# A change to a kernel

A Trainium2 kernel in Tile for eight cores. Each change is traced through the code before it is run; then its result is given, and at the end why.

## The inputs

From the reference program:

~~~python
kernel_name = 'mk_seq_preln_d1_jaxref_r4_01d07f'
~~~

The reference program's inputs, by name, type and shape, before any split over the cores:

~~~text
L0_attn_x: bfloat16 [16, 512, 256]
L0_attn_W_in: bfloat16 [768, 256]
L0_attn_W_out: bfloat16 [256, 384]
L0_attn_A_log: bfloat16 [384, 8]
L0_attn_B: bfloat16 [384, 8]
L0_attn_C: bfloat16 [384, 8]
L0_attn_ln_in_g: bfloat16 [256]
L0_attn_ln_in_b: bfloat16 [256]
L0_attn_ln_out_g: bfloat16 [256]
L0_attn_ln_out_b: bfloat16 [256]
L0_ffn_w1: bfloat16 [8, 1024, 256]
L0_ffn_w2: bfloat16 [8, 256, 512]
L0_ffn_router_w: bfloat16 [8, 256]
~~~

## The kernel

This version passes the check below.

~~~python
from concourse import mybir
import concourse.bass as bass
from concourse.dve_ops import TENSOR_MUL_SAT
from concourse.libnrt import PhysicalAddress
from concourse.replica_groups import get_dma_mask_from_physical, logical_to_physical_core_id
F32 = mybir.dt.float32
BF = mybir.dt.bfloat16
FH = mybir.dt.float16
U16 = mybir.dt.uint16
I32 = mybir.dt.int32
OP = mybir.AluOpType
AF = mybir.ActivationFunctionType
AX = mybir.AxisListType
D = 256
DI = 384
NG = 24
YS = 64.0
EPS = 1e-5
LN001 = -4.605170185988091
LN09 = -0.10536051565782628
TANH5 = 0.9999092042625951
def input_shard_spec():
    return {"L0_attn_x": (("core_a", "core_b", "hbm"), None, None)}
def kernel(tc, ins, outs):
    nc = tc.nc
    v, s, g, t = nc.vector, nc.scalar, nc.gpsimd, nc.tensor
    out = outs[0]
    x_d = ins["L0_attn_x"][:, :, :].flatten_outer_dims()
    with (
        tc.sbuf_pool(name="cst", bufs=1) as cp,
        tc.sbuf_pool(name="wrk", bufs=2) as wp,
        tc.sbuf_pool(name="wr1", bufs=1) as w1p,
        tc.psum_pool(name="ps", bufs=1) as pp,
    ):
        fctx = tc.sbuf_pool(name="front", bufs=1)
        fp = fctx.__enter__()
        keep = ("big", "every", "x2", "xb", "z2", "pos", "pw", "cnt0", "cnt1", "cnt2", "cnt3", "ixs0", "ixs1", "ixs2", "ixs3", "idb", "idh", "fin", "woutT", "gof",
                "rwT", "jr", "jm", "neghalf", "tri", "ones", "sel16", "e256", "rmp")
        def ct(shape, dt, name):
            return (cp if name in keep else fp).tile(shape, dt, name=name, tag=name)
        x = ct([128, 8, D], BF, "x")
        xv = x_d.rearrange("(c j) d -> c j d", j=8)
        nc.sync.dma_start(x[:, 0:4, :], xv[:, 0:4, :])
        nc.sync.dma_start(x[:, 4:8, :], xv[:, 4:8, :])
        winT = ct([128, 2, 768], BF, "winT")
        nc.sync.dma_start_transpose(winT[:], ins["L0_attn_W_in"][:, :])
        woutT = ct([128, 3, D], BF, "woutT")
        nc.sync.dma_start_transpose(woutT[:], ins["L0_attn_W_out"][:, :])
        big = ct([128, 5, 8192], FH, "big")
        w1v = [big[:, q, :].bitcast(BF).rearrange("p (e k f) -> p e k f", e=4, k=2) for q in (0, 2)]
        w2T = big[:, 4, :].bitcast(BF).rearrange("p (e m d) -> p e m d", e=8, m=4)
        for e in range(8):
            nc.sync.dma_start_transpose(w1v[e // 4][:, e % 4, :, :], ins["L0_ffn_w1"][e])
            nc.sync.dma_start_transpose(w2T[:, e, :, :], ins["L0_ffn_w2"][e])
        every = ct([128, 4, 8, 512], BF, "every")
        evf = every[:].rearrange("p q r f -> p (q r f)")
        def yv(q, a, n):
            return big[:, q, a : a + n]
        par = ct([16, 3, NG, 8], BF, "par")
        for i, n in enumerate(("L0_attn_A_log", "L0_attn_B", "L0_attn_C")):
            s.dma_start(par[:, i, :, :], ins[n][:, :].rearrange("(g p) d -> p g d", p=16))
        gb = ct([128, 2, 2], BF, "gb")
        for i, n in enumerate(("L0_attn_ln_in_g", "L0_attn_ln_in_b")):
            s.dma_start(gb[:, i, :], ins[n][:].rearrange("(k p) -> p k", p=128))
        rw = ct([8, D], BF, "rw")
        s.dma_start(rw[:], ins["L0_ffn_router_w"][:, :])
        gob = ct([128, 2, D], BF, "gob")
        for i, n in enumerate(("L0_attn_ln_out_g", "L0_attn_ln_out_b")):
            s.dma_start(gob[:, i, :], ins[n][:].unsqueeze(0).to_broadcast([128, D]))
        ramp = ct([128, 128], F32, "ramp")
        g.iota(ramp[:], [[1, 128]], base=0, channel_multiplier=-1, allow_small_or_imprecise_dtypes=True)
        idh = ct([128, 128], FH, "idh")
        v.tensor_scalar(idh[:], ramp[:], 0.0, None, OP.is_equal)
        idb = ct([128, 128], BF, "idb")
        v.tensor_scalar(idb[:], ramp[:], 0.0, None, OP.is_equal)
        neghalf = ct([128, 8], F32, "neghalf")
        v.memset(neghalf[:], -0.5)
        gbf = ct([128, 2, 2], F32, "gbf")
        v.tensor_copy(gbf[:], gb[:])
        st1 = ct([128, 8, 6], F32, "st1")
        mv1 = ct([128, 8, 2], F32, "mv1")
        vv = ct([128, 8], F32, "vv")
        r1 = ct([128, 8], F32, "r1")
        nm1 = ct([128, 8], F32, "nm1")
        for j in range(8):
            v.bn_stats(st1[:, j, :], x[:, j, :])
            v.bn_aggr(mv1[:, j, :], st1[:, j, :])
            if j % 4 == 3:
                hs = slice(j - 3, j + 1)
                v.tensor_scalar(vv[:, hs], mv1[:, hs, 1], 1.0 + EPS, EPS * EPS, OP.mult, OP.add)
                g.tensor_tensor(r1[:, hs], vv[:, hs], neghalf[:, hs], OP.pow)
                v.scalar_tensor_tensor(nm1[:, hs], mv1[:, hs, 0], -1.0, r1[:, hs], OP.mult, OP.mult)
        xh = yv(3, 6144, 2048).rearrange("p (j d) -> p j d", j=8)
        for j in range(8):
            if j % 2:
                s.activation(xh[:, j, :], x[:, j, :], AF.Identity, scale=r1[:, j : j + 1], bias=nm1[:, j : j + 1])
            else:
                v.tensor_scalar(xh[:, j, :], x[:, j, :], r1[:, j : j + 1], nm1[:, j : j + 1], OP.mult, OP.add)
        xnT = yv(1, 6144, 2048).rearrange("p (k j c) -> p k j c", k=2, j=8)
        for h in range(2):
            for k in range(2):
                pT = pp.tile([128, 4, 128], FH, name="pT", tag="dy"[(h + k) % 2])
                for jj4 in range(4):
                    t.transpose(pT[:, jj4, :], xh[:, 4 * h + jj4, k * 128 : (k + 1) * 128], idh[:])
                o = xnT[:, k, 4 * h : 4 * h + 4, :]
                if h == 0:
                    s.activation(o, pT[:], AF.Identity, scale=gbf[:, 0, k : k + 1], bias=gbf[:, 1, k : k + 1])
                else:
                    v.tensor_scalar(o, pT[:], gbf[:, 0, k : k + 1], gbf[:, 1, k : k + 1], OP.mult, OP.add)
        r3 = ramp[:].rearrange("q (a b) -> q a b", b=16)
        eq = ct([128, 8, 16], F32, "eq")
        v.tensor_scalar(eq[:], r3, 0.0, None, OP.is_equal)
        dlt = ct([128, 16], F32, "dlt")
        v.tensor_reduce(dlt[:], eq[:].rearrange("q a b -> q b a"), AX.X, OP.add)
        jm = ct([128, 8], F32, "jm")
        v.tensor_reduce(jm[:], eq[:], AX.X, OP.add)
        jr = ct([128, 8], F32, "jr")
        g.iota(jr[:], [[1, 8]], base=0, channel_multiplier=0, allow_small_or_imprecise_dtypes=True)
        jj = ct([128, 8], F32, "jj")
        jcol = ct([128, 1], F32, "jcol")
        v.tensor_tensor(jj[:], jm[:], jr[:], OP.mult)
        v.tensor_reduce(jcol[:], jj[:], AX.X, OP.add)
        sg = ct([128, 8], F32, "sg")
        v.memset(sg[:], 1.0)
        v.memset(sg[:, 1::2], -1.0)
        ram2 = ct([128, 15, 16], F32, "ram2")
        g.iota(ram2[:], [[-16, 15], [1, 16]], base=112, channel_multiplier=-1, allow_small_or_imprecise_dtypes=True)
        eqr = ct([128, 15, 16], FH, "eqr")
        v.tensor_scalar(eqr[:], ram2[:], 0.0, None, OP.is_equal)
        sgp = ct([128, 1], F32, "sgp")
        v.tensor_tensor(jj[:], jm[:], sg[:], OP.mult)
        v.tensor_reduce(sgp[:], jj[:], AX.X, OP.add)
        m7 = ct([128, 1], F32, "m7")
        v.tensor_scalar(m7[:], jcol[:], -1.0, 7.0, OP.mult, OP.add)
        jp1 = ct([128, 8], F32, "jp1")
        v.tensor_scalar(jp1[:], jr[:], 1.0, None, OP.add)
        tri = ct([128, 128], BF, "tri")
        v.tensor_scalar(tri[:], ramp[:], 0.0, None, OP.is_gt)
        ones = ct([128, 128], BF, "ones")
        v.memset(ones[:], 1.0)
        sel16 = ct([128, 128], F32, "sel16")
        v.tensor_copy(sel16[:].rearrange("c (a b) -> c a b", b=16), dlt[:].unsqueeze(1).to_broadcast([128, 8, 16]))
        e256 = ct([128, 8], F32, "e256")
        v.tensor_scalar(e256[:], jr[:], 256.0, -1.0, OP.mult, OP.add)
        rmp = ct([128, 256], FH, "rmp")
        g.iota(rmp[:], [[1, 256]], base=0, channel_multiplier=0, allow_small_or_imprecise_dtypes=True)
        sel = ct([16, 128], BF, "sel")
        v.tensor_copy(sel[:].rearrange("p (j q) -> p j q", q=16), idb[0:16, 0:16].unsqueeze(1).to_broadcast([16, 8, 16]))
        pA = pp.tile([128, 512], F32, name="pA", tag="g0")
        pB = pp.tile([128, 512], F32, name="pB", tag="g1")
        pf = par[:].rearrange("p i g d -> p (i g d)")
        t.matmul(pA[:, 0:384], sel[:], pf[:, 0:384], start=True, stop=True)
        t.matmul(pB[:, 0:192], sel[:], pf[:, 384:576], start=True, stop=True)
        lnd = ct([128, NG, 8], F32, "lnd")
        v.tensor_scalar(lnd[:].rearrange("q g d -> q (g d)"), pA[:, 0:192], LN001, 0.0, OP.max, OP.min)
        v.tensor_scalar(lnd[:], lnd[:], LN09, None, OP.add)
        bw = ct([128, NG, 8], F32, "bw")
        wv = ct([128, NG, 8], F32, "wv")
        s.activation(bw[:].rearrange("q g d -> q (g d)"), pA[:, 192:384], AF.Copy, scale=0.1 * YS)
        v.tensor_tensor(wv[:].rearrange("q g d -> q (g d)"), bw[:].rearrange("q g d -> q (g d)"), pB[:, 0:192], OP.mult)
        def dmul(eng, dst, vals, msk):
            return eng.tensor_tensor(
                dst.rearrange("q g (a p) -> q (g a) p", p=16),
                vals[:].rearrange("q g a -> q (g a)").unsqueeze(2).to_broadcast([128, NG * 8, 16]),
                msk[:].unsqueeze(1).to_broadcast([128, NG * 8, 16]),
                OP.mult,
            )
        dltL = ct([128, 16], F32, "dltL")
        v.tensor_scalar(dltL[:], dlt[:], sgp[:], -1.0, OP.mult, OP.mult)
        eL = ct([128, NG, 8], F32, "eL")
        s.activation(eL[:], lnd[:], AF.Exp, scale=m7[:])
        Lm = yv(1, 0, 3072).rearrange("p (g c) -> p g c", g=NG)
        dmul(g, Lm, eL, dltL)
        tmp = ct([128, NG, 8], F32, "tmp")
        lnds = ct([128, NG], F32, "lnds")
        wds = ct([128, NG], F32, "wds")
        jmb = jm[:].unsqueeze(1).to_broadcast([128, NG, 8])
        v.tensor_tensor(tmp[:], lnd[:], jmb, OP.mult)
        v.tensor_reduce(lnds[:], tmp[:], AX.X, OP.add)
        v.tensor_tensor(tmp[:], wv[:], jmb, OP.mult)
        v.tensor_reduce(wds[:], tmp[:], AX.X, OP.add)
        e3 = ct([128, NG, 8], F32, "e3")
        v.tensor_tensor(e3[:], lnds[:].unsqueeze(2).to_broadcast([128, NG, 8]), jp1[:].unsqueeze(1).to_broadcast([128, NG, 8]), OP.mult)
        s.activation(e3[:], e3[:], AF.Exp)
        d8 = ct([128, NG], F32, "d8")
        v.tensor_copy(d8[:], e3[:, :, 7])
        D8 = evf[:, 0:3072].bitcast(FH).rearrange("p (g c) -> p g c", g=NG)
        s.activation(D8, d8[:].unsqueeze(2).to_broadcast([128, NG, 128]), AF.Copy)
        v.memset(D8.rearrange("q g (b c) -> q g b c", b=2)[:, :, :, 0], 0.0)
        v.tensor_tensor(e3[:], e3[:], wds[:].unsqueeze(2).to_broadcast([128, NG, 8]), OP.mult)
        sgn = ct([128, 8], F32, "sgn")
        v.tensor_scalar(sgn[:], sg[:], -1.0, None, OP.mult)
        v.tensor_tensor(e3[:], e3[:], sgn[:].unsqueeze(1).to_broadcast([128, NG, 8]), OP.mult)
        W3 = yv(1, 3072, 3072).rearrange("p (g c) -> p g c", g=NG)
        w3_ins = dmul(g, W3, e3, dlt)
        ek = ct([128, NG, 8], F32, "ek")
        s.activation(ek[:], lnd[:], AF.Exp, scale=jcol[:])
        v.tensor_tensor(ek[:], ek[:], wv[:], OP.mult)
        kv = ct([128, NG], F32, "kv")
        v.tensor_reduce(kv[:], ek[:], AX.X, OP.add)
        kf = ct([128, NG], FH, "kf")
        v.tensor_scalar(kf[:], kv[:], sgp[:], None, OP.mult)
        pk = pp.tile([128, 8, NG], F32, name="pk", tag="u1")
        for a in range(8):
            t.matmul(pk[:, a, :], eqr[:, 7 - a : 15 - a, :].rearrange("q a b -> q (a b)"), kf[:], start=True, stop=True)
        kv2 = ct([128, NG, 8], F32, "kv2")
        v.tensor_copy(kv2[:].rearrange("q g a -> q a g"), pk[:])
        Km = yv(3, 0, 3072).rearrange("p (g c) -> p g c", g=NG)
        dmul(v, Km, kv2, dlt)
        om = ct([128, NG, 8], F32, "om")
        edec = ct([128, NG, 8], F32, "edec")
        s.activation(edec[:], lnd[:], AF.Exp)
        warm = ct([128, 1], F32, "warm")
        s.activation(warm[:], edec[:, 0, 0:1], AF.Silu)
        ab = ct([128, NG, 8], F32, "ab")
        s.activation(ab[:], bw[:], AF.Abs)
        aw = ct([128, NG, 8], F32, "aw")
        s.activation(aw[:], wv[:], AF.Abs)
        sc = ct([128, NG], F32, "sc")
        mn = ct([128, NG], F32, "mn")
        fl = ct([128, NG, 9], BF, "fl")
        bad = ct([1, 1], I32, "bad")
        def check_clips():
            g.tensor_scalar(om[:], edec[:], -YS, YS, OP.mult, OP.add)
            g.tensor_tensor(ab[:], ab[:], om[:], OP.subtract)
            g.tensor_scalar(fl[:, :, 0:8], ab[:], 0.0, None, OP.is_gt)
            v.tensor_reduce(sc[:], aw[:], AX.X, OP.add)
            v.tensor_reduce(mn[:], om[:], AX.X, OP.min)
            g.tensor_tensor(sc[:], sc[:], mn[:], OP.subtract)
            g.tensor_scalar(fl[:, :, 8], sc[:], 0.0, None, OP.is_gt)
            pfl = pp.tile([1, 216], F32, name="pfl", tag="d")
            t.matmul(pfl[:], ones[:, 0:1], fl[:].rearrange("q g d -> q (g d)"), start=True, stop=True)
            cntb = ct([1, 1], F32, "cntb")
            v.tensor_reduce(cntb[:], pfl[:], AX.X, OP.add)
            v.tensor_scalar(bad[:], cntb[:], 1.0, None, OP.min)
        pR = pp.tile([128, 2, 8], BF, name="pR", tag="u0")
        rwT = ct([128, 2, 8], BF, "rwT")
        for k in range(2):
            t.transpose(pR[:, k, :], rw[:, k * 128 : (k + 1) * 128], idb[0:8, 0:8])
        v.tensor_copy(rwT[:], pR[:])
        gof = ct([128, D], F32, "gof")
        v.tensor_copy(gof[:], gob[:, 0, :])
        X = evf[:, 6144:9216].bitcast(FH).rearrange("p (g j c) -> p g j c", g=NG, j=8)
        T = evf[:, 9216:12288].bitcast(FH).rearrange("p (g j c) -> p g j c", g=NG, j=8)
        xT = yv(3, 3072, 3072).rearrange("p (g c) -> p g c", g=NG)
        Z = ct([128, 8, NG, 16], FH, "Z")
        def inproj(blk):
            gs = slice(8 * blk, 8 * blk + 8)
            for off in (0, 384):
                for hj in range(2):
                    ps = pp.tile([128, 4, 128], F32, name="ps", tag="%s%d" % ("gu"[off // 384], hj))
                    for i in range(4):
                        for k in range(2):
                            t.matmul(
                                ps[:, i, :], xnT[:, k, 4 * hj + i, :],
                                winT[:, k, off + 128 * blk : off + 128 * blk + 128], start=(k == 0), stop=(k == 1),
                            )
                    i_ = ps[:].rearrange("c j (g p) -> c g j p", p=16)
                    if off == 0:
                        v.tensor_scalar(X[:, gs, 4 * hj : 4 * hj + 4, :], i_, 5.0, -5.0, OP.min, OP.max)
                    else:
                        s.activation(T[:, gs, 4 * hj : 4 * hj + 4, :], i_, AF.Tanh)
            Tf = T[:, gs].rearrange("c g j p -> c (g j p)")
            v.tensor_scalar(Tf, Tf, TANH5, -TANH5, OP.min, OP.max)
            pT2 = pp.tile([128, 8, 128], FH, name="pT2", tag="d")
            for gg in range(8):
                t.transpose(pT2[:, gg, :], X[:, 8 * blk + gg, :, :].rearrange("c j p -> c (j p)"), idh[:])
            s.activation(xT[:, gs, :], pT2[:], AF.Copy)
        def ssm(q):
            pu = pp.tile([128, 512], F32, name="pu", tag="a%d" % (q % 2))
            for gg in range(4):
                gi = q * 4 + gg
                t.matmul(pu[:, gg * 128 : gg * 128 + 128], Lm[:, gi, :], xT[:, gi, :], start=True, stop=True)
            S = wp.tile([128, 513], FH, name="S", tag="S")
            v.tensor_tensor_scan(
                S[:, 1:513], D8[:, q * 4 : q * 4 + 4, :].rearrange("q g c -> q (g c)"), pu[:], 0.0, OP.mult, OP.add,
            )
            v.memset(S[:, 0:512].rearrange("q (a c) -> q a c", c=64)[:, :, 0], 0.0)
            py = pp.tile([128, 512], F32, name="py", tag=("y", "u1")[q % 2])
            for gg in range(4):
                gi = q * 4 + gg
                t.matmul(py[:, gg * 128 : gg * 128 + 128], xT[:, gi, :], Km[:, gi, :], start=True, stop=False)
                t.matmul(py[:, gg * 128 : gg * 128 + 128], S[:, gg * 128 : gg * 128 + 128], W3[:, gi, :], start=False, stop=True)
            v.tensor_tensor(
                Z[:, :, q * 4 : q * 4 + 4, :].rearrange("c j g p -> c g j p"),
                py[:].rearrange("c (g j p) -> c g j p", g=4, j=8), T[:, q * 4 : q * 4 + 4, :, :], OP.mult,
            )
        def stepwise():
            xs = yv(1, 0, 6144).rearrange("p (j g b c) -> p j g b c", j=8, g=6, b=2)[0:16]
            dec = ct([16, NG, 8], F32, "dec")
            v.tensor_scalar(dec[:], edec[0:16], -1.0, None, OP.mult)
            b01 = ct([16, NG, 8], F32, "b01")
            v.tensor_scalar(b01[:], par[:, 1], 0.1, None, OP.mult)
            cf = ct([16, NG, 8], F32, "cf")
            v.tensor_copy(cf[:], par[:, 2])
            hst = ct([16, 6, 2, 8], F32, "hst")
            inc = ct([16, 6, 2, 8], F32, "inc")
            yst = ct([16, 6, 2], F32, "yst")
            for gq in range(4):
                gs = slice(6 * gq, 6 * gq + 6)
                for j in range(8):
                    nc.sync.dma_start(out=xs[:, j].rearrange("p g b c -> p g (b c)"), in_=xT[16 * j : 16 * j + 16, gs, :])
                v.memset(hst[:], 0.0)
                def over_b(w):
                    return w[:, gs, :].unsqueeze(2).to_broadcast([16, 6, 2, 8])
                with tc.For_i(0, 64, 1) as i:
                    with tc.For_i(0, 8, 1) as j:
                        xj = xs[:, bass.ds(j, 1), :, :, bass.ds(i, 1)].rearrange("p o g b q -> p (o g) b q")
                        v.tensor_tensor(inc[:], xj.to_broadcast([16, 6, 2, 8]), over_b(b01), OP.mult)
                        v.tensor_tensor(hst[:], hst[:], over_b(dec), OP.mult)
                        v.tensor_tensor(hst[:], hst[:], inc[:], OP.add)
                        v.tensor_scalar(hst[:], hst[:], 5.0, -5.0, OP.min, OP.max)
                        v.tensor_tensor(inc[:], hst[:], over_b(cf), OP.mult)
                        v.tensor_reduce(yst[:], inc[:], AX.X, OP.add)
                        v.tensor_scalar(yst[:], yst[:], 5.0, -5.0, OP.min, OP.max)
                        v.tensor_scalar(xj, yst[:].unsqueeze(3), YS, None, OP.mult)
                for j in range(8):
                    nc.sync.dma_start(out=xT[16 * j : 16 * j + 16, gs, :], in_=xs[:, j].rearrange("p g b c -> p g (b c)"))
            for q in range(6):
                pyt = pp.tile([128, 4, 128], FH, name="pyt", tag="y")
                for gg in range(4):
                    t.transpose(pyt[:, gg, :], xT[:, 4 * q + gg, :], idh[:])
                v.tensor_tensor(
                    Z[:, :, q * 4 : q * 4 + 4, :].rearrange("c j g p -> c g j p"),
                    pyt[:].rearrange("c g (j p) -> c g j p", p=16), T[:, q * 4 : q * 4 + 4, :, :], OP.mult,
                )
        inproj(0)
        inproj(1)
        ssm(0)
        ssm(1)
        inproj(2)
        for q in range(2, 6):
            ssm(q)
        with tc.issue_after(w3_ins.ins if hasattr(w3_ins, "ins") else w3_ins):
            check_clips()
        flag = nc.values_load(
            bad[0:1, 0:1], min_val=0, max_val=1, skip_runtime_bounds_check_because="a count clamped to 1",
        )
        with tc.If(flag > 0):
            stepwise()
        xb = ct([128, 8, D], F32, "xb")
        with tc.issue_after(w3_ins.ins if hasattr(w3_ins, "ins") else w3_ins):
            g.tensor_tensor(xb[:], x[:], gob[:, 1, :].unsqueeze(1).to_broadcast([128, 8, D]), OP.add)
            for a, b in ((12288, 16384), (3072, 6144)):
                g.memset(evf[:, a:b], 0.0)
        x2 = xb
        z2 = ct([128, 8, D], FH, "z2")
        pos = ct([128, 8, 8], F32, "pos")
        pw = ct([128, 8, 2], F32, "pw")
        cnt = [ct([1, 8], I32, "cnt%d" % h) for h in range(4)]
        ixs = [ct([128, 33], U16, "ixs%d" % h) for h in range(4)]
        for h in range(4):
            v.memset(ixs[h][:, 32:33], 0)
        def wt(shape, dt, name):
            return wp.tile(shape, dt, name=name, tag=name)
        def bc(ap, shape):
            return ap.to_broadcast(shape)
        def w4(shape, dt, name, h):
            return w1p.tile(shape, dt, name=name, tag="%s%d" % (name, h))
        live = {}
        ring = [0]
        def bank():
            ring[0] += 1
            return ("g0", "u0", "g1", "u1", "a0", "a1")[ring[0] % 6]
        def pz_(h, i, tag=None):
            tag = tag or bank()
            pz = pp.tile([128, 3, 128], FH, name="pz", tag=tag)
            if i == 0:
                live["zT", h] = wt([128, 2, 3, 128], FH, "zT")
            zT = live["zT", h]
            for k in range(3):
                t.transpose(pz[:, k, :], Z[:, 2 * h + i, 8 * k : 8 * k + 8, :].rearrange("c g p -> c (g p)"), idh[:])
            if h == 0 and i == 1:
                v.tensor_copy(zT[:, i], pz[:])
            else:
                s.activation(zT[:, i], pz[:], AF.Copy)
        def po_(h, tag=None):
            tag = tag or bank()
            zT = live["zT", h]
            po = pp.tile([128, 2, D], F32, name="po", tag=tag)
            for i in range(2):
                for k in range(3):
                    t.matmul(po[:, i, :], zT[:, i, k, :], woutT[:, k, :], start=(k == 0), stop=(k == 2))
            live["po", h] = po
        def oc_(h):
            po = live["po", h]
            oc = w4([128, 2, D], F32, "oc", h)
            v.tensor_scalar(oc[:], po[:], 5.0 * YS, -5.0 * YS, OP.min, OP.max)
            st = w4([128, 2, 6], F32, "st", h)
            live[h] = oc, st
        def st_(h, i):
            oc, st = live[h]
            v.bn_stats(st[:, i, :], oc[:, i, :])
        def ro_(h):
            oc, st = live[h]
            mv = w4([128, 2, 2], F32, "mv", h)
            for i in range(2):
                v.bn_aggr(mv[:, i, :], st[:, i, :])
            va = w4([128, 2], F32, "va", h)
            v.tensor_scalar(va[:], mv[:, :, 1], EPS * YS * YS, None, OP.add)
            ro = w4([128, 2], F32, "ro", h)
            g.tensor_tensor(ro[:], va[:], neghalf[:, 0:2], OP.pow)
            live[h] = oc, mv, ro
        def g_(h, i):
            oc, mv, ro = live[h]
            if h < 3:
                v.scalar_tensor_tensor(oc[:, i, :], oc[:, i, :], mv[:, i, 0:1], gof[:], OP.subtract, OP.mult)
            else:
                if i == 0:
                    nm = w4([128, 2], F32, "nm", h)
                    v.scalar_tensor_tensor(nm[:], mv[:, :, 0], -1.0, ro[:], OP.mult, OP.mult)
                    live["nm", h] = nm
                nm = live["nm", h]
                s.activation(oc[:, i, :], oc[:, i, :], AF.Identity, scale=ro[:, i : i + 1], bias=nm[:, i : i + 1])
                if i == 1:
                    g.tensor_tensor(oc[:], oc[:], gof[:].unsqueeze(1).to_broadcast([128, 2, D]), OP.mult)
                    x2h = x2[:, 2 * h : 2 * h + 2, :]
                    g.tensor_tensor(x2h, oc[:], x2h, OP.add)
        def x_(h, i):
            oc, mv, ro = live[h]
            j = 2 * h + i
            if h < 3:
                v.scalar_tensor_tensor(x2[:, j, :], oc[:, i, :], ro[:, i : i + 1], x2[:, j, :], OP.mult, OP.add)
        def s2_(h, i):
            if i == 0:
                live["st2", h] = w4([128, 2, 6], F32, "st2", h)
            v.bn_stats(live["st2", h][:, i, :], x2[:, 2 * h + i, :])
        def r2_(h):
            st2 = live["st2", h]
            mv2 = w4([128, 2, 2], F32, "mv2", h)
            for i in range(2):
                v.bn_aggr(mv2[:, i, :], st2[:, i, :])
            va2 = w4([128, 2], F32, "va2", h)
            v.tensor_scalar(va2[:], mv2[:, :, 1], EPS, None, OP.add)
            r2 = w4([128, 2], F32, "r2", h)
            g.tensor_tensor(r2[:], va2[:], neghalf[:, 0:2], OP.pow)
            live[h] = mv2, r2
        def nm2_(h):
            mv2, r2 = live[h]
            nm2 = w4([128, 2], F32, "nm2", h)
            v.scalar_tensor_tensor(nm2[:], mv2[:, :, 0], -1.0, r2[:], OP.mult, OP.mult)
            live[h] = nm2, r2
        def z_(h, i):
            nm2, r2 = live[h]
            j = 2 * h + i
            if h == 0 and i == 1:
                v.tensor_scalar(z2[:, j, :], x2[:, j, :], r2[:, i : i + 1], nm2[:, i : i + 1], OP.mult, OP.add)
            else:
                s.activation(z2[:, j, :], x2[:, j, :], AF.Identity, scale=r2[:, i : i + 1], bias=nm2[:, i : i + 1])
        def tr_(h):
            pz2 = pp.tile([128, 2, 2, 128], FH, name="pz2", tag=bank())
            z2T = w4([128, 2, 2, 128], FH, "z2T", h)
            for i in range(2):
                for k in range(2):
                    t.transpose(pz2[:, i, k, :], z2[:, 2 * h + i, k * 128 : k * 128 + 128], idh[:])
            s.activation(z2T[:], pz2[:], AF.Copy)
            live["z2T", h] = z2T
        def busy(n):
            wm = pp.tile([128, 512], F32, name="wm", tag="y")
            for _ in range(n):
                t.matmul(wm[:], w1v[0][:, 0, 0, 0:128], w1v[0][:, 0, 0, 0:512], start=True, stop=True)
        def logits_(h):
            z2T = live["z2T", h]
            rt = pp.tile([128, 16], F32, name="rt", tag=bank())
            for i in range(2):
                for k in range(2):
                    t.matmul(rt[:, 8 * i : 8 * i + 8], z2T[:, i, k, :], rwT[:, k, :], start=(k == 0), stop=(k == 1))
            lg = w4([128, 2, 8], F32, "lg", h)
            v.tensor_copy(lg[:].rearrange("c j e -> c (j e)"), rt[:])
            live["lg", h] = lg
        def router_a(h):
            lg = live["lg", h]
            mx = w4([128, 2, 8], F32, "mx", h)
            mi = w4([128, 2, 8], U16, "mi", h)
            for i in range(2):
                v.max(mx[:, i, :], lg[:, i, :])
            for i in range(2):
                v.max_index(mi[:, i, :], mx[:, i, :], lg[:, i, :])
            mk = w4([128, 2, 2, 8], F32, "mk", h)
            for k in range(2):
                v.tensor_tensor(
                    mk[:, k], jr[:].unsqueeze(1).to_broadcast([128, 2, 8]),
                    mi[:, :, k : k + 1].to_broadcast([128, 2, 8]), OP.is_equal,
                )
            msk = w4([128, 2, 8], BF, "msk", h)
            v.tensor_tensor(msk[:], mk[:, 0], mk[:, 1], OP.add)
            live["r", h] = mx, mk, msk
        def ranks(h):
            mx, mk, msk = live["r", h]
            rt = pp.tile([128, 24], F32, name="rk", tag=bank())
            live["rt", h] = rt
            for i in range(2):
                t.matmul(rt[:, 16:24], ones[:], msk[:, i, :], start=(i == 0), stop=(i == 1))
            t.matmul(rt[:, 0:8], tri[:], msk[:, 0, :], start=True, stop=True)
            t.matmul(rt[:, 8:16], ones[:], msk[:, 0, :], start=True, stop=False)
            t.matmul(rt[:, 8:16], tri[:], msk[:, 1, :], start=False, stop=True)
        def router_r(h):
            rt = live["rt", h]
            mx, mk, msk = live["r", h]
            v.tensor_scalar(cnt[h][:], rt[0:1, 16:24], 1.0, None, OP.max)
            pr = w4([128, 2, 8], F32, "pr", h)
            v.scalar_tensor_tensor(pr[:].rearrange("c j e -> c (j e)"), rt[:, 0:16], 1.0, msk[:].rearrange("c j e -> c (j e)"), OP.add, OP.mult)
            v.tensor_scalar(pos[:, 2 * h : 2 * h + 2, :], pr[:], -1.0, None, OP.add)
            live["r", h] = mx, mk, pr
        def router_b(h):
            mx, mk, pr = live["r", h]
            g.tensor_tensor(pr[:], pr[:], e256[:].unsqueeze(1).to_broadcast([128, 2, 8]), OP.add)
            g.tensor_tensor(mk[:], mk[:], pr[:].unsqueeze(1).to_broadcast([128, 2, 2, 8]), OP.mult)
            dl = w4([128, 2, 8], F32, "dl", h)
            g.tensor_tensor(dl[:], mx[:], bc(mx[:, :, 0:1], [128, 2, 8]), OP.subtract)
            th = w4([128, 2, 8], F32, "th", h)
            s.activation(th[:], dl[:], AF.Tanh, scale=0.5)
            live["r", h] = mk, th
        def router_c(h):
            mk, th = live["r", h]
            ix = w4([128, 2, 2], F32, "ix", h)
            v.tensor_reduce(ix[:], mk[:], AX.X, OP.add)
            den = w4([128, 2, 8], F32, "den", h)
            v.tensor_scalar(den[:], th[:], -1.0, 1.0, OP.mult, OP.add)
            v.reciprocal(den[:], den[:])
            ixm = w4([128, 4, 8], F32, "ixm", h)
            g.tensor_tensor(
                ixm[:], ix[:].rearrange("c k j -> c (k j)").unsqueeze(2).to_broadcast([128, 4, 8]),
                jm[:].unsqueeze(1).to_broadcast([128, 4, 8]), OP.mult,
            )
            ex = w4([128, 2, 8], F32, "ex", h)
            g.tensor_scalar(ex[:], th[:], 1.0, None, OP.add)
            g.tensor_tensor(ex[:], ex[:], den[:], OP.mult)
            live["r", h] = ixm, ex
        def router_d(h):
            ixm, ex = live["r", h]
            sm = w4([128, 2], F32, "sm", h)
            v.tensor_reduce(sm[:], ex[:], AX.X, OP.add)
            v.reciprocal(sm[:], sm[:])
            v.tensor_tensor(pw[:, 2 * h : 2 * h + 2, :], ex[:, :, 0:2], sm[:].unsqueeze(2).to_broadcast([128, 2, 2]), OP.mult)
            pi = pp.tile([128, 32], F32, name="pi", tag=bank())
            t.matmul(pi[:], sel16[:], ixm[:].rearrange("c a m -> c (a m)"), start=True, stop=True)
            v.tensor_copy(ixs[h][:, 0:32], pi[:])
        fin = cp.tile([128, 8, D], BF, name="fin")
        ET = mybir.EngineType
        why = "counts of 256 tokens, at least 1"
        sh = {}
        engs = ((t, ET.PE), (v, ET.DVE), (s, ET.Activation))
        nv = {}
        def counts(h):
            for eng, et in engs:
                _, nv[et, h] = nc.values_load_multi_w_load_instructions(
                    cnt[h][0:1, 0:8], engines=[et], min_val=1, max_val=256,
                    skip_runtime_bounds_check_because=why,
                )
        def shapes(h, e):
            for eng, et in engs:
                one = (1, nv[et, h][e])
                if eng is t:
                    shp = [[one]]
                elif eng is v:
                    shp = [[one], [one, (256, 2)], [one, (264, 2)]]
                else:
                    shp = [[one, (256, 2)], [one, (264, 2)], [(2, nv[et, h][e]), (1, 2)]]
                sh[et, h, e] = [eng.shape_register(3 * e + q) for q in range(len(shp))]
                eng.move_shape(sh[et, h, e], shp)
        def Yq(h):
            return big[:, 1 + 2 * (h % 2), 0:4096]
        ohs, zds, a1s = {}, {}, {}
        def onehot(h, e):
            if e == 0:
                counts(h)
            shapes(h, e)
            oh = wp.tile([128, 2, 256], BF, name="oh", tag="oh%d" % (e % 2))
            r = sh[ET.DVE, h, e][0]
            for i in range(2):
                v.tensor_scalar(
                    oh[:, i, :].shape_from_register(r), rmp[:].shape_from_register(r),
                    pos[:, 2 * h + i, e : e + 1], None, OP.is_equal,
                )
            ohs[h, e] = oh
        def disp(h, e):
            pd = pp.tile([128, 2, 256], F32, name="pd", tag="d")
            r = sh[ET.PE, h, e][0]
            oh = ohs[h, e]
            for k in range(2):
                for i in range(2):
                    t.matmul(
                        pd[:, k, :].shape_from_register(r), z2[:, 2 * h + i, k * 128 : k * 128 + 128],
                        oh[:, i, :].shape_from_register(r), start=(i == 0), stop=(i == 1),
                    )
            zd = wp.tile([128, 2, 256], BF, name="zd", tag="zd")
            r = sh[ET.Activation, h, e][0]
            s.activation(zd[:].shape_from_register(r), pd[:].shape_from_register(r), AF.Copy)
            zds[h, e] = zd
        def w1(h, e):
            zd = zds[h, e]
            r = sh[ET.PE, h, e][0]
            ra = sh[ET.Activation, h, e]
            rd = sh[ET.DVE, h, e]
            for mm in range(2):
                pg = pp.tile([128, 2, 256], F32, name="pg", tag=bank())
                pu = pp.tile([128, 2, 256], F32, name="pu", tag=bank())
                for p_, off in ((pg, 0), (pu, 512)):
                    for m2 in range(2):
                        o = off + (2 * mm + m2) * 128
                        for k in range(2):
                            t.matmul(
                                p_[:, m2, :].shape_from_register(r), w1v[e // 4][:, e % 4, k, o : o + 128],
                                zd[:, k, :].shape_from_register(r), start=(k == 0), stop=(k == 1),
                            )
                si = wp.tile([128, 2, 264], FH, name="si", tag="si")
                s.activation(si[:, :, 0:256].shape_from_register(ra[1]), pg[:].shape_from_register(ra[0]), AF.Silu)
                a1 = wp.tile([128, 2, 256], BF, name="a1", tag="a1%d" % mm)
                v.custom_op(
                    TENSOR_MUL_SAT, out=a1[:].shape_from_register(rd[1]), in0=pu[:].shape_from_register(rd[1]),
                    in1=si[:, :, 0:256].shape_from_register(rd[2]), s0=3.0e38, s1=-3.0e38,
                )
                a1s[h, e, mm] = a1
        def w2(h, e):
            py = pp.tile([128, 2, 256], F32, name="py", tag="y")
            r = sh[ET.PE, h, e][0]
            for hh in range(2):
                for m in range(4):
                    t.matmul(
                        py[:, hh, :].shape_from_register(r), w2T[:, e, m, hh * 128 : hh * 128 + 128],
                        a1s[h, e, m // 2][:, m % 2, :].shape_from_register(r), start=(m == 0), stop=(m == 3),
                    )
            r = sh[ET.Activation, h, e]
            Y = Yq(h).rearrange("p (e n q) -> p e q n", e=8, q=2)
            s.activation(Y[:, e].shape_from_register(r[2]), py[:].shape_from_register(r[0]), AF.Copy)
        Gs = {}
        def gather(h):
            Gs[h] = wt([128, 516], F32, "G")
            g.indirect_copy(Gs[h][:], Yq(h).bitcast(F32), ixs[h][:], i_know_this_is_slow=True)
        def combine(h, i):
            Gh = Gs[h][:].bitcast(FH).rearrange("p (n q) -> p n q", q=2)
            j = 2 * h + i
            f12 = []
            for k in range(2):
                pc = pp.tile([128, 2, 128], F32, name="pc", tag=bank())
                for hh in range(2):
                    o = k * 256 + i * 128
                    t.matmul(pc[:, hh, :], Gh[:, o : o + 128, hh], idh[:], start=True, stop=True)
                f = wt([128, D], F32, "f%d" % k)
                y = pc[:].rearrange("c a b -> c (a b)")
                if k == 0:
                    v.scalar_tensor_tensor(f[:], y, pw[:, j, 0:1], x2[:, j, :], OP.mult, OP.add)
                else:
                    s.activation(f[:], y, AF.Copy, scale=pw[:, j, 1:2])
                f12.append(f)
            f1, f2 = f12
            (v if h == 3 else g).tensor_tensor(fin[:, j, :], f1[:], f2[:], OP.add)
        def front():
            pz_(0, 0, "u0")
            pz_(0, 1, "d")
            po_(0, "g0")
            pz_(1, 0, "a0")
            pz_(1, 1, "u0")
            oc_(0)
            st_(0, 0)
            st_(0, 1)
            ro_(0)
            g_(0, 0)
            g_(0, 1)
            po_(1, "g1")
            busy(8)
            oc_(1)
            for i in range(2):
                x_(0, i)
            for i in range(2):
                s2_(0, i)
            r2_(0)
            st_(1, 0)
            st_(1, 1)
            ro_(1)
            nm2_(0)
            z_(0, 0)
            z_(0, 1)
            tr_(0)
            busy(2)
            logits_(0)
            busy(2)
            g_(1, 0)
            g_(1, 1)
            router_a(0)
            ranks(0)
            busy(5)
            x_(1, 0)
            router_r(0)
            x_(1, 1)
            s2_(1, 0)
            s2_(1, 1)
            r2_(1)
        early = {
            0: [(nm2_, 1), (z_, 1, 0)],
            3: [(router_a, 1)],
            4: [(router_r, 1), (st_, 2, 0)],
            5: [(g_, 2, 0)],
            6: [(x_, 2, 0), (s2_, 2, 0)],
            9: [(st_, 3, 0)],
            11: [(router_a, 2)],
            12: [(router_r, 2)],
            14: [(s2_, 3, 0)],
            19: [(router_a, 3)],
            20: [(router_r, 3)],
        }
        late = {
            0: [(z_, 1, 1), (pz_, 2, 0)],
            1: [(tr_, 1), (pz_, 2, 1)],
            2: [(logits_, 1), (po_, 2)],
            3: [(ranks, 1), (oc_, 2)],
            4: [(st_, 2, 1), (ro_, 2), (router_b, 0)],
            5: [(g_, 2, 1), (pz_, 3, 0)],
            6: [(x_, 2, 1), (s2_, 2, 1), (r2_, 2), (router_c, 0), (pz_, 3, 1)],
            7: [(nm2_, 2), (z_, 2, 0), (router_d, 0), (po_, 3)],
            8: [(z_, 2, 1), (oc_, 3), (router_b, 1)],
            9: [(tr_, 2), (st_, 3, 1), (ro_, 3)],
            10: [(logits_, 2), (g_, 3, 0)],
            11: [(ranks, 2), (g_, 3, 1)],
            12: [(router_c, 1)],
            13: [(router_b, 2), (router_d, 1)],
            14: [(s2_, 3, 1), (r2_, 3), (router_c, 2)],
            15: [(nm2_, 3), (z_, 3, 0), (router_d, 2)],
            16: [(z_, 3, 1)],
            17: [(tr_, 3)],
            18: [(logits_, 3)],
            19: [(ranks, 3)],
            20: [(router_b, 3)],
            21: [(router_c, 3)],
            22: [(router_d, 3)],
        }
        def moe():
            seq = [(h, e) for h in range(4) for e in range(8)]
            for i in range(2):
                onehot(*seq[i])
                disp(*seq[i])
            onehot(*seq[2])
            for i, (h, e) in enumerate(seq):
                if i + 3 < 32:
                    onehot(*seq[i + 3])
                for f in early.get(i, ()):
                    f[0](*f[1:])
                w1(h, e)
                if i + 2 < 32:
                    disp(*seq[i + 2])
                if i:
                    w2(*seq[i - 1])
                if h and e == 0:
                    gather(h - 1)
                if h and e == 4:
                    combine(h - 1, 0)
                if h and e == 6:
                    combine(h - 1, 1)
                    send(2 * h - 2, 2 * h, h - 1)
                for f in late.get(i, ()):
                    f[0](*f[1:])
            w2(3, 7)
            gather(3)
            for i in range(2):
                combine(3, i)
                send(6 + i, 7 + i, 3 + i)
        def send(a, b, q):
            mine = fin[:, a:b, :].rearrange("c j d -> c (j d)")
            if q == 0:
                cc.wait_entry_barrier(synchronizes=[fin[:]])
            ev = evf[:, 2048 * a : 2048 * b].rearrange("p (r f) -> p r f", r=8)
            for arm in tc.SwitchCoreId([ET.Pool], n=128):
                rank = arm.logical % 8
                root = arm.logical - rank
                me, dst = [logical_to_physical_core_id(q) for q in (arm.logical, root)]
                pa = PhysicalAddress.from_phys(dst)
                if rank:
                    cc.remote_dma(
                        ev[:, rank, :], mine, remote_sem=cc.sems[q], pid=pa.pnc, routing_id=pa.rid,
                        dma_engine_mask=get_dma_mask_from_physical(me, dst),
                    )
                else:
                    n = sum(get_dma_mask_from_physical(logical_to_physical_core_id(root + q), dst).bit_count() for q in range(1, 8))
                    cc.wait_inc(cc.sems[q], n, acquire=[ev[:, 1:8, :]])
            ov = out[:, :, :].flatten_outer_dims().rearrange("(r c j) d -> c r j d", r=8, j=8)[:, :, a:b, :]
            nc.sync.dma_start(out=ov[:, 0], in_=mine.rearrange("c (j d) -> c j d", j=b - a))
            nc.sync.dma_start(out=ov[:, 1:8], in_=ev[:, 1:8, :].rearrange("c r (j d) -> c r j d", j=b - a))
        with tc.collective(replica_groups=[list(range(8))], shared_outs=[every[:]], sems=5) as cc:
            with tc.manual_schedule(engines={ET.PE, ET.Activation, ET.DVE}):
                front()
                moe()
        fctx.__exit__(None, None, None)
~~~

## The check

Each version is built for the chip and then run in the instruction-level simulator with its race detector on. The run must end, and the outputs must be finite and agree with the reference within bounds. A version can fail by a data race, a semaphore race, a deadlock, NaN or inf, wrong values, a read of memory that it has not written, or a refusal by the build. The simulator fills memory that was never written with NaN and refuses most reads of bytes that still belong to an earlier tile. Tile gives a tile its slot at its first write; tiles of one tag take their slots in the order in which the code first writes them, while other ready work may be reordered; a deadlock over slots is found when the kernel is built.

## Change 1, to the kernel above

~~~diff
--- before.py
+++ after.py
@@ -358,7 +358,7 @@
         def w4(shape, dt, name, h):
             return w1p.tile(shape, dt, name=name, tag="%s%d" % (name, h))
         live = {}
-        ring = [0]
+        ring = [-1]
         def bank():
             ring[0] += 1
             return ("g0", "u0", "g1", "u1", "a0", "a1")[ring[0] % 6]
@@ -385,7 +385,11 @@
         def oc_(h):
             po = live["po", h]
             oc = w4([128, 2, D], F32, "oc", h)
-            v.tensor_scalar(oc[:], po[:], 5.0 * YS, -5.0 * YS, OP.min, OP.max)
+            if h < 3:
+                v.tensor_scalar(oc[:], po[:], 5.0 * YS, -5.0 * YS, OP.min, OP.max)
+            else:
+                s.activation(oc[:], po[:], AF.Copy)
+                g.tensor_scalar(oc[:], oc[:], 5.0 * YS, -5.0 * YS, OP.min, OP.max)
             st = w4([128, 2, 6], F32, "st", h)
             live[h] = oc, st
         def st_(h, i):
@@ -519,13 +523,12 @@
             v.tensor_scalar(den[:], th[:], -1.0, 1.0, OP.mult, OP.add)
             v.reciprocal(den[:], den[:])
             ixm = w4([128, 4, 8], F32, "ixm", h)
-            g.tensor_tensor(
+            v.tensor_tensor(
                 ixm[:], ix[:].rearrange("c k j -> c (k j)").unsqueeze(2).to_broadcast([128, 4, 8]),
                 jm[:].unsqueeze(1).to_broadcast([128, 4, 8]), OP.mult,
             )
             ex = w4([128, 2, 8], F32, "ex", h)
-            g.tensor_scalar(ex[:], th[:], 1.0, None, OP.add)
-            g.tensor_tensor(ex[:], ex[:], den[:], OP.mult)
+            v.scalar_tensor_tensor(ex[:], th[:], 1.0, den[:], OP.add, OP.mult)
             live["r", h] = ixm, ex
         def router_d(h):
             ixm, ex = live["r", h]
@@ -659,7 +662,12 @@
             g_(0, 0)
             g_(0, 1)
             po_(1, "g1")
-            busy(8)
+            pz_(2, 0, "y")
+            pz_(2, 1, "d")
+            pz_(3, 0, "a0")
+            pz_(3, 1, "u0")
+            po_(2, "u1")
+            po_(3, "a1")
             oc_(1)
             for i in range(2):
                 x_(0, i)
@@ -676,6 +684,7 @@
             busy(2)
             logits_(0)
             busy(2)
+            oc_(3)
             g_(1, 0)
             g_(1, 1)
             router_a(0)
@@ -687,43 +696,36 @@
             s2_(1, 0)
             s2_(1, 1)
             r2_(1)
+            oc_(2)
+            router_b(0)
         early = {
-            0: [(nm2_, 1), (z_, 1, 0)],
+            0: [(nm2_, 1)],
             3: [(router_a, 1)],
-            4: [(router_r, 1), (st_, 2, 0)],
-            5: [(g_, 2, 0)],
-            6: [(x_, 2, 0), (s2_, 2, 0)],
-            9: [(st_, 3, 0)],
-            11: [(router_a, 2)],
-            12: [(router_r, 2)],
-            14: [(s2_, 3, 0)],
-            19: [(router_a, 3)],
-            20: [(router_r, 3)],
+            4: [(router_r, 1)],
         }
         late = {
-            0: [(z_, 1, 1), (pz_, 2, 0)],
-            1: [(tr_, 1), (pz_, 2, 1)],
-            2: [(logits_, 1), (po_, 2)],
-            3: [(ranks, 1), (oc_, 2)],
-            4: [(st_, 2, 1), (ro_, 2), (router_b, 0)],
-            5: [(g_, 2, 1), (pz_, 3, 0)],
-            6: [(x_, 2, 1), (s2_, 2, 1), (r2_, 2), (router_c, 0), (pz_, 3, 1)],
-            7: [(nm2_, 2), (z_, 2, 0), (router_d, 0), (po_, 3)],
-            8: [(z_, 2, 1), (oc_, 3), (router_b, 1)],
-            9: [(tr_, 2), (st_, 3, 1), (ro_, 3)],
-            10: [(logits_, 2), (g_, 3, 0)],
-            11: [(ranks, 2), (g_, 3, 1)],
-            12: [(router_c, 1)],
-            13: [(router_b, 2), (router_d, 1)],
-            14: [(s2_, 3, 1), (r2_, 3), (router_c, 2)],
-            15: [(nm2_, 3), (z_, 3, 0), (router_d, 2)],
-            16: [(z_, 3, 1)],
-            17: [(tr_, 3)],
-            18: [(logits_, 3)],
-            19: [(ranks, 3)],
+            0: [(z_, 1, 0), (z_, 1, 1), (st_, 2, 0), (st_, 2, 1), (ro_, 2)],
+            1: [(tr_, 1), (st_, 3, 0), (router_c, 0)],
+            2: [(logits_, 1), (g_, 2, 0), (st_, 3, 1), (ro_, 3), (router_d, 0)],
+            3: [(ranks, 1), (g_, 2, 1), (x_, 2, 0)],
+            4: [(x_, 2, 1), (s2_, 2, 0), (g_, 3, 0), (router_b, 1)],
+            5: [(s2_, 2, 1), (r2_, 2), (g_, 3, 1)],
+            6: [(nm2_, 2), (z_, 2, 0), (router_c, 1)],
+            7: [(z_, 2, 1), (router_d, 1)],
+            8: [(tr_, 2)],
+            9: [(logits_, 2), (s2_, 3, 0)],
+            10: [(router_a, 2), (s2_, 3, 1), (r2_, 3)],
+            11: [(ranks, 2)],
+            12: [(router_r, 2), (nm2_, 3), (z_, 3, 0)],
+            13: [(z_, 3, 1), (router_b, 2)],
+            14: [(tr_, 3)],
+            15: [(logits_, 3), (router_c, 2)],
+            16: [(router_a, 3)],
+            17: [(ranks, 3), (router_d, 2)],
+            18: [(router_r, 3)],
             20: [(router_b, 3)],
-            21: [(router_c, 3)],
-            22: [(router_d, 3)],
+            22: [(router_c, 3)],
+            23: [(router_d, 3)],
         }
         def moe():
             seq = [(h, e) for h in range(4) for e in range(8)]
~~~

### Trace

1. The diff in order:
 - `ring = [-1]`: shifts the rotation of `bank()` over g0, u0, g1, u1, a0, a1.
 - `oc_`: for h=3, an ACT copy of `po` to `oc`, then an in-place clip on Pool.
 - `router_c`: `ixm` moves to DVE; `ex` becomes one DVE `scalar_tensor_tensor`.
 - `front`: `busy(8)` goes; `pz_(2,·)`, `pz_(3,·)`, `po_(2,"u1")`, `po_(3,"a1")` enter on tags y, d, a0, u0, u1, a1; `oc_(3)`, `oc_(2)`, `router_b(0)` are added.
 - `early`/`late`: the chains for h=0..3 are moved.

2. Do the `zT` tiles fit two slots? Tag `zT` in `wp` has bufs=2. zT(0) and zT(1) hold the slots; `po_(0)` and `po_(1)` are both issued before `pz_(2,0)`. zT(2) takes the slot freed by `po_(0)`, and zT(3) the one freed by `po_(1)`. `po_(2)` and `po_(3)` then read two live tiles, and no fifth exists. No cycle.

3. PSUM tags in `front`. `pz_(2,0,"y")` follows the last `py`/`pyt`. `pz_(2,1,"d")` follows `pz_(0,1,"d")`, whose DVE copy is already traced. `pz_(3,0,"a0")` follows `pz_(1,0)`, and `pz_(3,1,"u0")` follows `pz_(1,1)`; both were copied by ACT inside `pz_`. `po_(2)` stays in u1 and `po_(3)` in a1 until their `oc_`.
 Ring calls: `tr_(0)` gets index 0, g0, where `oc_(0)` has read po(0); `logits_(0)` gets u0, where pz(3,1) was copied; `ranks(0)` gets g1, where `oc_(1)` has read po(1). None is u1 or a1. With the old start of 0, `ranks(0)` would have taken u1, held until `oc_(2)` near the end of `front`. `busy` uses y after pz(2,0) was copied. First trip of `w1(0,0)`: u1, a0, a1, g0; `oc_(3)` and `oc_(2)` precede it.

4. Is the new `oc_(3)` legal and ordered? ACT reads PSUM fp32 and writes SBUF. The Pool op has only SBUF operands, which matters because the Trainium skill's PSUM page says GpSimd cannot access PSUM. Bounds 320 and -320 are kept. ACT write, Pool rewrite and `bn_stats` in `st_(3,0)` touch the same tile, so Tile's dependencies put waits between them. The a1 bank is released by the ACT read. The `oc3` tag and size do not change.

5. `router_c` on DVE: `ixm` is [128,4,8] from two step-0 broadcasts in SBUF, all from partition 0. `ex = (th + 1.0) * den` equals the former pair of operations. `den` is complete after `reciprocal` on the same engine; the Trainium skill's Vector page warns that the pipeline drain does not make such a read safe, but Tile tracks the tile and supplies the semaphore. Values are unchanged.

6. The moved schedule, by who writes before whom:
 - h=0: `router_b` ends `front`, c at late 1, d at late 2; `gather(0)` at i=8.
 - h=1: `nm2_` early 0, both `z_` late 0, `tr_` late 1, logits late 2, `router_a` early 3, ranks late 3, `router_r` early 4. `onehot(1,0)` is issued at i=5 and `disp(1,0)` at i=6. b, c, d come at 4, 6, 7, before `gather(1)` at i=16.
 - h=2: `st_`/`ro_` 0, `g_` 2 and 3, `x_` 3 and 4, `s2_` 4 and 5, `nm2_` 6, `z_` 6 and 7, `tr_` 8, logits 9, a 10, ranks 11, r 12. `onehot(2,0)` is at i=13. b, c, d are at 13, 15, 17; `gather(2)` at i=24.
 - h=3: `st_` 1 and 2, `ro_` 2, `g_` 4 and 5, `s2_` 9 and 10, `nm2_` 12, `z_` 12 and 13, `tr_` 14, logits 15, a 16, ranks 17, r 18. `onehot(3,0)` is at i=21; d at 23, before the final gather.
 The tuple in `live[h]` also changes in the required order: oc/st, then mv/ro, then mv2/r2, then nm2/r2. Every key exists before use.

7. Does any ring tile outlive six further calls? `tr_`, `logits_`, `router_d` and `combine` read their banks at once; only `ranks` leaves its tile for a later call. ranks(1): `router_r(1)` comes before any further `bank()`. ranks(3): late 17 to late 18 holds only `w1(2,2)`, four calls.
 ranks(2): late 11 to late 12 holds `w1(1,4)`, four calls, plus `combine(0,0)` at i=12 (h=1, e=4), two calls. The sixth is pc with k=1, on the very bank of rk(2), while `router_r(2)` is traced after it.

8. Does step 7 close a cycle? PE reaches the k=1 matmul and needs rk(2) released, hence the two DVE reads in `router_r(2)`. DVE's earlier work is `onehot(1,7)`, the two `custom_op`s of `w1(1,4)`, and the k=0 `scalar_tensor_tensor`. Those need pg/pu, `si` and pc k=0, all produced by PE and ACT before the k=1 matmul. The read of pc k=1 is `s.activation(f[:], y, AF.Copy, ...)`, on ACT and not on DVE; its Pool add is not awaited by DVE before `router_r(2)`. rk(2)'s own matmuls are earlier on PE. So DVE arrives, releases the bank, and PE resumes. First-write order on the tag is rk then pc, as the code has it. This is a stall, provided `manual_schedule` fixes order per engine; its definition is not printed.

9. Neighbouring waits: removed `busy(8)` only wrote an unread `wm`. The Pool clip of oc(3) needs only ACT work earlier in the trace, so no loop forms through Pool. `send`, its semaphores and `every` are untouched. `pos` and `cnt` slices are per h, so later chains do not disturb open blocks.

10. Weighing: operands, values, zT slots and the early po banks hold. The riskiest new access is pc k=1 reusing the bank of rk(2) before `router_r(2)` is traced; what closes it is that the pc read there is on ACT, leaving DVE free to run `router_r(2)`. A pass is expected, with a slot deadlock at build as the remaining danger.

Verdict before the run: it passes the check (chance of passing: 70 in 100).

### Result

The version passed the check.

## Why change 1 passed

A near version deadlocked:

~~~text
concourse.bass_interp.DeadlockException: Deadlock detected!
Tile rk_1026 (needed by I-1027, InstMatmult from kernel.py::497) is waiting for a slot of tag 'u1' of pool 'ps' (bufs=1); all of that tag's slots are held by po_947.
If the tiles on a line above must be live at the same time, raise bufs= for their tag or give some of them another tag.
Core 0, ins I-1028, InstMatmult from kernel.py::497 deadlocked waiting for instruction I-1027, InstMatmult from kernel.py::497 to start in instruction I-1028
Core 0, ins I-1029, InstMatmult from kernel.py::498 deadlocked waiting for instruction I-1028, InstMatmult from kernel.py::497 to start in instruction I-1029
[cut]
~~~

From that version to this one:

~~~diff
--- before.py
+++ after.py
@@ -359,5 +359,5 @@
             return w1p.tile(shape, dt, name=name, tag="%s%d" % (name, h))
         live = {}
-        ring = [0]
+        ring = [-1]
         def bank():
             ring[0] += 1
~~~

The place most easily broken is the bank of `ranks(0)`. `po_(2, "u1")` fills u1 early in `front`. Its only reader, `oc_(2)`, is a DVE operation traced after `router_r(0)`, which reads the tile that `ranks(0)` writes.

In `front` only `tr_(0)`, `logits_(0)` and `ranks(0)` call `bank()`, because every `pz_` and `po_` passes a tag. With `ring = [-1]` they get g0, u0 and g1. The earlier g1 tile, po(1), is read by `oc_(1)` well before, so `ranks(0)` does not have to wait for its bank.

With `ring = [0]`, the one line that differs, they get u0, g1 and u1. PE then waits for `oc_(2)`, while DVE waits in `router_r(0)` for PE. The message names this wait: `rk_1026` waits for tag 'u1', "held by po_947". The message does not print h, but the code settles that `po_947` is po(2): `po_(2,"u1")` is the only `po_` on u1.

The deciding rule combines the code and the message: pool `ps` has one buffer per tag, so a tile waits for the last reader of the previous one, and where `manual_schedule` keeps an engine's order, that reader must not stand behind the waiting tile's own consumer on that engine.

On a chip. No chip run of this version is shown, and a pass in the simulator leaves that open.

The trace in hindsight. The forecast was right. Step 3 decided it: it derived g0, u0, g1 and said that the old start would put `ranks(0)` on u1, which is the near version's failure.

Step 7 is false in one count. It says "late 17 to late 18 holds only `w1(2,2)`, four calls", but `late[17]` also runs `router_d(2)` after `ranks(3)`, and that calls `bank()`. The count is five, still short of the six that would reuse the bank.

Step 8 rested on `manual_schedule` keeping order per engine, which is not printed. The pass settles that the reuse of rk(2)'s bank in `combine(0,0)` does not deadlock. Step 10 ranked that reuse highest, although u1 in `front` is where the near version broke.

To carry over. When tiles on fixed tags are moved among tiles that draw tags from a rotating `bank()`, count the calls from the start value, and check that no drawn tag is still held by a tile whose reader stands, on the same engine, behind the consumer of the newly drawn tile.
